# A change to a kernel

A Trainium2 kernel in raw Bass. Each change is traced through the code before it is run; then its result is given, and at the end why.

## The inputs

From the reference program:

~~~python
kernel_name = 'mk_decoder_postln_d1_seqx_r4_9bcf09'
~~~

The reference program's inputs, by name, type and shape:

~~~text
x: float32 [8, 256, 256]
ctx_1024: float32 [8, 120, 256]
L0_attn_Wq: float32 [4, 256, 256]
L0_attn_Wk: float32 [4, 256, 256]
L0_attn_Wv: float32 [4, 256, 256]
L0_attn_Wo: float32 [4, 256, 256]
L0_attn_bo: float32 [4, 256]
L0_attn_ln1_g: float32 [4, 256]
L0_attn_ln1_b: float32 [4, 256]
L0_attn_W1: float32 [4, 256, 1024]
L0_attn_b1: float32 [4, 1024]
L0_attn_W2: float32 [4, 1024, 256]
L0_attn_b2: float32 [4, 256]
L0_attn_ln2_g: float32 [4, 256]
L0_attn_ln2_b: float32 [4, 256]
L0_xattn_Wq: float32 [256, 1024]
L0_xattn_Wkv: float32 [256, 2048]
L0_xattn_Wout: float32 [1024, 256]
L0_xattn_bout: float32 [256]
L0_ffn_fc1_A: float32 [64, 256, 64]
L0_ffn_fc1_B: float32 [64, 64, 1024]
L0_ffn_fc2_A: float32 [64, 1024, 64]
L0_ffn_fc2_B: float32 [64, 64, 256]
L0_ffn_fc1_logits: float32 [64]
L0_ffn_fc2_logits: float32 [64]
~~~

## The kernel

This version passes the check below. Parts that the changes do not touch are left out, as marked.

~~~python
from contextlib import ExitStack
import concourse.bass as bass
from concourse import mybir
F32 = mybir.dt.float32
F32R = mybir.dt.float32r
BF16 = mybir.dt.bfloat16
I32 = mybir.dt.int32
ALU = mybir.AluOpType
ACT = mybir.ActivationFunctionType
AX_X = mybir.AxisListType.X
P = 128
B, T, D = 8, 256, 256
DC = D // P
DEPTH = 4
FF = 4 * D
# ... lines 16 to 19 left out
TILES = 4
TOK = TILES * P
ITEMS = B * T // TOK
# ... lines 23 to 31 left out
def build(nc, x_in, Wq, Wk, Wv, Wo, bo, ln1_g, ln1_b, W1, b1, W2, b2, ln2_g, ln2_b,
          ctx_in, Wkv, Wout, bout, fc1_A, fc1_B, fc2_A, fc2_B, fc1_logits, fc2_logits, out):
    with ExitStack() as ctx:
        def sb(name, shape, dt=F32):
            return ctx.enter_context(nc.sbuf_tensor(name, shape, dt))
        def sem(name):
            return ctx.enter_context(nc.semaphore(name))
        x = sb("x", [P, ITEMS * TILES, D])
        wa = sb("wa", [P, 2, DC, 768], F32R)
        wo = sb("wo", [P, 2, DC, D], F32R)
        w1 = sb("w1", [P, 2, DC, FF], F32R)
# ... lines 43 to 50 stand in the diff
        b1_rows = sb("b1_rows", [DEPTH * FC, P])
        slot_mark = sb("slot_mark", [P, 2])
        loaded_mark = sb("loaded_mark", [P, ITEMS * TILES])
        ident = sb("ident", [P, P])
# ... lines 55 to 59 left out
        xt = [sb("xt1", [P, 2, DC, TOK], F32R), sb("xt2", [P, 2, DC, TOK], F32R)]
        ht = sb("ht", [P, 2, FC, TOK], F32R)
        scratch = sb("scratch", [P, 9760])
        v8 = scratch[:, 0:1056].rearrange("p (t h e) -> p t h e", t=TILES, h=2 * NH)
        qk = scratch[:, 1056:2080].rearrange("p (t d) -> p t d", t=TILES)
        qexp = scratch[:, 2080:2592].rearrange("p (t d) -> p t d", t=TILES)
        qf = scratch[:, 2080:2592]
        kexp = scratch[:, 2592:3104].rearrange("p (t d) -> p t d", t=TILES)
        qnt = scratch[:, 3104:3616]
# ... lines 69 to 74 stand in the diff
        wvt = scratch[:, 2048:4096].rearrange("p (j i) -> p j i", j=FC)
        wout_raw = raw_a[:, :, :].rearrange("p c n -> p (c n)").rearrange("p (j n) -> p j n", j=FC)
        ctxt = raw_a[:, :, :].rearrange("p c (b t) -> p c b t", b=B)
        wv_raw = raw_f[:, :].rearrange("p (c n) -> p c n", c=DC)
        big_raw = scratch[:, 4096:8192].rearrange("p (r n) -> p r n", r=4)
        small_raw = raw_f[:, 1024:2048].rearrange("p (r n) -> p r n", r=4)
        ctx_mean = sb("ctx_mean", [P, DC, B])
        tstats, tmv = sb("tstats", [P, TILES, 6]), sb("tmv", [P, TILES, 2])
        tvar, trstd = sb("tvar", [P, TILES]), sb("trstd", [P, TILES])
        top = scratch[0:PRIMS, 8736:9760]
# ... lines 85 to 94 left out
        mv = [sb("mv1", [P, TILES, 2]), sb("mv2", [P, TILES, 2])]
        var = [sb("var1", [P, TILES]), sb("var2", [P, TILES])]
        rstd = [sb("rstd1", [P, TILES]), sb("rstd2", [P, TILES])]
# ... lines 98 to 103 left out
        wvo = ctxn[:, :, :, :].rearrange("p b t n -> p (b t n)")[:, 0:512].rearrange("p (c n) -> p c n", c=DC)
# ... lines 105 to 107 left out
        at = sb("at", [P, 2, DC, TOK], F32R)
        big = [[buf[:, i, :, :].rearrange("p c n -> p (c n)") for i in range(2)] for buf in (at, xt[0])]
        small = [[kt[:, i, D * r:D * r + D] for i in range(2)] for r in range(2)]
# ... lines 111 to 119 left out
        x_loaded = [sem(f"x_loaded{p}") for p in range(ITEMS)]
        raw_a_loaded, raw_w1_loaded, raw_w2_loaded = sem("raw_a_loaded"), sem("raw_w1_loaded"), sem("raw_w2_loaded")
        vec_a_loaded, vec_f_loaded, b1_loaded = sem("vec_a_loaded"), sem("vec_f_loaded"), sem("b1_loaded")
        const_step, const_ready, zero_ready = sem("const_step"), sem("const_ready"), sem("zero_ready")
        wa_hi, wa_ready, wo_hi, wo_ready = sem("wa_hi"), sem("wa_ready"), sem("wo_hi"), sem("wo_ready")
        w1_hi, w1_ready, w2_hi, w2_ready = sem("w1_hi"), sem("w1_ready"), sem("w2_hi"), sem("w2_ready")
        ln_stats = [sem("ln1_stats"), sem("ln2_stats")]
# ... lines 127 to 133 stand in the diff
        xt_hi = [sem("xt1_hi"), sem("xt2_hi")]
        xt_lo = [sem("xt1_lo"), sem("xt2_lo")]
        qk_psum, q_hi, k_hi, q_lo, k_lo = sem("qk_psum"), sem("q_hi"), sem("k_hi"), sem("q_lo"), sem("k_lo")
        tok_psum, tok_out = sem("tok_psum"), sem("tok_out")
        qmax_done, qsub_done, qexp_done, kexp_done = sem("qmax_done"), sem("qsub_done"), sem("qexp_done"), sem("kexp_done")
        qsum_done, qrec_done, qn_done, krelu_done, kf_done = (
            sem("qsum_done"), sem("qrec_done"), sem("qn_done"), sem("krelu_done"), sem("kf_done"))
        qnt_psum, qnt_out, ctx_psum, kcum_done, krec_done, ctxn_done, lin_psum, lin_hi, lin_lo = (
            sem("qnt_psum"), sem("qnt_out"), sem("ctx_psum"), sem("kcum_done"), sem("krec_done"),
            sem("ctxn_done"), sem("lin_psum"), sem("lin_hi"), sem("lin_lo"))
        s_psum, smax_done, nmax_done, exp_done = sem("s_psum"), sem("smax_done"), sem("nmax_done"), sem("exp_done")
        pt_psum, pt_out_act, pt_out_dve, pv_psum, prec_done, aloc_done = (
            sem("pt_psum"), sem("pt_out_act"), sem("pt_out_dve"), sem("pv_psum"), sem("prec_done"), sem("aloc_done"))
        al_psum, al_hi, al_lo, wo_psum, res1 = sem("al_psum"), sem("al_hi"), sem("al_lo"), sem("wo_psum"), sem("res1")
        h_psum, gelu_done, h_hi, h_lo, y_psum, res2 = (
            sem("h_psum"), sem("gelu_done"), sem("h_hi"), sem("h_lo"), sem("y_psum"), sem("res2"))
        top_wcol_psum = sem("top_wcol_psum")
        b1_turn = sem("b1_turn")
        stored, b1_psum, b1_ready = sem("stored"), sem("b1_psum"), sem("b1_ready")
        logits_loaded, top_const, top_step, top_exp, top_sum, top_w, top_idx, top_wcol, index_ready = (
            sem(n) for n in ("logits_loaded", "top_const", "top_step", "top_exp", "top_sum", "top_w", "top_idx",
                             "top_wcol", "index_ready"))
        x0_loaded, wv_loaded, wout_loaded, ctx_loaded, bout_loaded = (
            sem(n) for n in ("x0_loaded", "wv_loaded", "wout_loaded", "ctx_loaded", "bout_loaded"))
        big_loaded = [sem(f"big_loaded{r}") for r in range(4)]
        small_loaded = [sem(f"small_loaded{r}") for r in range(4)]
        t_sum, t_stats, t_mv, t_var, t_rstd, t_norm, t_bout = (
            sem(n) for n in ("t_sum", "t_stats", "t_mv", "t_var", "t_rstd", "t_norm", "t_bout"))
        wvt_psum, wvt_out, wvo_psum, wvo_out, ctxt_psum, ctxt_out, ctx_sum, ctxt_ready, cross_psum, cross_added = (
            sem(n) for n in ("wvt_psum", "wvt_out", "wvo_psum", "wvo_out", "ctxt_psum", "ctxt_out", "ctx_sum",
                             "ctxt_ready", "cross_psum", "cross_added"))
        at_psum, big_hi, big_lo, small_hi, small_lo, pair_done, comp_hi, comp_lo = (
            sem(n) for n in ("at_psum", "big_hi", "big_lo", "small_hi", "small_lo", "pair_done", "comp_hi", "comp_lo"))
        f_xt_psum, f_xt_hi, f_xt_lo, f_h_psum, f_gelu, f_h_hi, f_h_lo, f_y_psum, f_res = (
            sem(n) for n in ("f_xt_psum", "f_xt_hi", "f_xt_lo", "f_h_psum", "f_gelu", "f_h_hi", "f_h_lo", "f_y_psum",
# ... lines 169 to 171 left out
        def slot(p):
            return slice(TILES * p, TILES * p + TILES)
        def w1_part(k):
            c, s = k // 2, k % 2
            def dst(i):
                return w1[:, i, c, :].rearrange("q (m p) -> q p m", p=P)[:, 64 * s:64 * s + 64, :]
            return dst, A[:, k, :].rearrange("q (p m) -> q p m", m=FC)
# ... lines 179 to 182 left out
        def w2_part(k):
            def dst(i):
                return w2[:, i, 2 * k:2 * k + 2, :].rearrange("p m n -> p (m n)")
            return dst, A[:, k, :]
        def load_a(sp, l, first=False):
            if not first:
                sp.wait_ge(wo_ready, l)
            for i, (w, lo, hi, at_col) in enumerate((
                    (Wq, 0, P, 0), (Wk, 0, P, P), (Wv, 0, D, 2 * P), (Wq, P, D, 4 * P), (Wk, P, D, 5 * P),
                    (Wo, 0, D, 6 * P))):
                src = w[bass.ds(l, 1)].rearrange("a (c p) n -> p (a c) n", p=P)[:, :, lo:hi]
                sp.dma_start(raw_a[:, :, at_col:at_col + hi - lo], src).then_inc(raw_a_loaded, 16)
        def load_w1(sp, l, first=False):
            if not first:
                sp.wait_ge(w2_ready, l)
            sp.dma_start(raw_f[:, :].rearrange("p (c n) -> p c n", c=DC),
                         W1[bass.ds(l, 1)].rearrange("a (c p) n -> p (a c) n", p=P)).then_inc(raw_w1_loaded, 16)
        def load_w2(sp, l):
            sp.wait_ge(w1_ready, l + 1)
# ... lines 202 to 214 stand in the diff
            sp.dma_start(x[:, slot(0), :], x_in[0:2].rearrange("b (s p) d -> p (b s) d", p=P)).then_inc(x_loaded[0], 16)
            load_vec(sp, 0, 0)
            load_a(sp, 0, first=True)
            for p in range(1, ITEMS):
                sp.dma_start(x[:, slot(p), :],
                             x_in[2 * p:2 * p + 2].rearrange("b (s p) d -> p (b s) d", p=P)).then_inc(x_loaded[p], 16)
            sp.dma_start(b1_rows[:, :], b1.rearrange("l (m p) -> (l m) p", p=P)).then_inc(b1_loaded, 16)
            for f, lg in enumerate((fc1_logits, fc2_logits)):
                sp.dma_start(lrow[:, f, :], lg.rearrange("(a n) -> a n", a=1).broadcast_to([PRIMS, PRIMS])).then_inc(logits_loaded, 16)
                sp.dma_start(lcol[:, f:f + 1], lg.rearrange("(p o) -> p o", o=1)).then_inc(logits_loaded, 16)
            load_w1(sp, 0, first=True)
            load_vec(sp, 0, 1)
            load_w2(sp, 0)
            with sp.Fori(0, DEPTH - 1) as l:
                load_a(sp, l + 1)
                load_w1(sp, l + 1)
                load_vec(sp, l + 1, 0, 4 * l + 3)
                load_vec(sp, l + 1, 1, 4 * l + 3)
                load_w2(sp, l + 1)
# ... lines 234 to 240 stand in the diff
            sp.wait_ge(wo_psum, 16 * DEPTH)
            sp.dma_start(ctx_raw, ctx_in.rearrange("b t d -> t b d")).then_inc(ctx_loaded, 16)
            sp.wait_ge(wvt_psum, 4)
            sp.wait_ge(index_ready, 1)
            def load_pair(f, g, kk, r, peel):
# ... lines 246 to 248 left out
                for j in range(2):
                    k = sp.value_load(index[0:1, bass.ds(f * TOPK + 2 * kk + j, 1)], min_val=0, max_val=PRIMS - 1)
                    rows = slice(RANK * j, RANK * j + RANK)
                    if f == 0:
                        sp.dma_start(small_raw[:, r, :].rearrange("p (c n) -> p c n", c=DC)[:, :, rows],
                                     fc1_A[bass.ds(k, 1)].rearrange("a (c p) r -> p (a c) r", p=P)).then_inc(small_loaded[r], 16)
                        sp.dma_start(big_raw[rows, r, :],
                                     fc1_B[bass.ds(k, 1)].rearrange("a r n -> (a r) n")).then_inc(big_loaded[r], 16)
                    else:
                        sp.dma_start(big_raw[:, r, :].rearrange("p (m n) -> p m n", m=FC)[:, :, rows],
                                     fc2_A[bass.ds(k, 1)].rearrange("a (p m) r -> p (a m) r", p=P)).then_inc(big_loaded[r], 16)
                        sp.dma_start(small_raw[rows, r, :],
# ... lines 261 to 267 stand in the diff
            sp.dma_start(x0, x_in.rearrange("b (s p) d -> p (b s) d", p=P)).then_inc(x0_loaded, 16)
            with sp.Fori(1, PAIRS // 4) as i:
                for r in range(4):
# ... lines 271 to 274 left out
            for p in range(ITEMS - 1):
                sp.wait_ge(t_norm, 2 * ITEMS + p + 1)
                sp.dma_start(out[2 * p:2 * p + 2].rearrange("b (s p) d -> p (b s) d", p=P), x[:, slot(p), :]).then_inc(stored, 16)
# ... lines 278 to 282 left out
        def split(pool, dst, src, hi_sem, ready, l):
            one = ones[:, :].broadcast_to([P, 2048]) if len(src.shape) == 2 else ones[:, :].rearrange(
                "p (a o) -> p a o", a=1).broadcast_to(list(src.shape))
            pool.tensor_tensor(dst[0], src, one, ALU.mult).then_inc(hi_sem, 1)
            pool.wait_ge(hi_sem, l + 1)
            pool.tensor_tensor(dst[1], src, dst[0].bitcast(F32), ALU.subtract).then_inc(ready, 1)
        def split_wa(pool, l, n=None):
            pool.wait_ge(raw_a_loaded, 96 * (l + 1))
            if n is not None:
                pool.wait_ge(tok_psum, 4 * n + 4)
            split(pool, [wa[:, i] for i in range(2)], raw_a[:, :, 0:768], wa_hi, wa_ready, l)
        def split_wo(pool, l, n=None):
            pool.wait_ge(raw_a_loaded, 96 * (l + 1))
            if n is not None:
                pool.wait_ge(wo_psum, 4 * n + 4)
            split(pool, [wo[:, i] for i in range(2)], raw_a[:, :, 768:1024], wo_hi, wo_ready, l)
        def split_w1(pool, l, n=None):
            pool.wait_ge(raw_w1_loaded, 16 * (l + 1))
            if n is not None:
                pool.wait_ge(h_psum, FC * n + FC)
            split(pool, [w1[:, i].rearrange("p c n -> p (c n)") for i in range(2)], raw_f[:, :], w1_hi, w1_ready, l)
        def split_w2(pool, l, n=None):
            pool.wait_ge(raw_w2_loaded, 16 * (l + 1))
            if n is not None:
                pool.wait_ge(y_psum, 4 * n + 4)
            split(pool, [w2[:, i].rearrange("p c n -> p (c n)") for i in range(2)], raw_f[:, :], w2_hi, w2_ready, l)
# ... lines 309 to 318 stand in the diff
            for h in range(NH):
                r = slice(E * h, E * h + E)
                last = pool.tensor_tensor(qm[r, 1, h, :], qf[r, :], qm[r, 0, h, :].bitcast(F32), ALU.subtract)
            last.then_inc(q_lo, 1)
            pool.wait_ge(q_lo, n + 1)
        def pool_h_lo(pool, n, m):
            pool.wait_ge(h_hi, FC * n + m + 1)
            pool.tensor_tensor(ht[:, 1, m, :], hf[:, m % 2, :], ht[:, 0, m, :].bitcast(F32),
                               ALU.subtract).then_inc(h_lo, 1)
        @block.gpsimd
        def _(pool):
# ... lines 330 to 359 left out
                               pattern=[[-1, PRIMS]], channel_multiplier=1).then_inc(top_const, 1)
            split_wa(pool, 0)
            pool.wait_ge(zero_ready, 1)
# ... lines 363 to 369 stand in the diff
                n = 4 * l + p + 1
# ... lines 371 to 384 stand in the diff
                if not mlp:
                    split_w2(pool, 0)
                if nxt:
# ... lines 388 to 390 left out
                    if not mlp:
# ... lines 392 to 397 left out
            step(0, -1, False, mlp=False)
            with pool.Fori(0, DEPTH - 1) as l:
                for p in range(ITEMS):
                    step(l, p, False)
            for p in range(ITEMS):
                step(DEPTH - 1, p, True)
# ... lines 404 to 408 left out
            for p in range(ITEMS):
                pool.wait_ge(res2, RES2_0 + 16 * (DEPTH - 1) + 4 * (p + 1))
                pool.tensor_tensor(x[:, slot(p), :], x[:, slot(p), :], x0[:, slot(p), :], ALU.add).then_inc(t_sum, 1)
            pool.wait_ge(bout_loaded, 16)
            for p in range(ITEMS):
                inverse_std(p)
                pool.wait_ge(t_norm, p + 1)
                pool.tensor_tensor(x[:, slot(p), :], x[:, slot(p), :],
                                   vec_a[:, 0:1, :].broadcast_to([P, TILES, D]), ALU.add).then_inc(t_bout, 1)
            for p in range(ITEMS):
                inverse_std(ITEMS + p)
            for p in range(ITEMS):
                for m in range(FC):
                    pool.wait_ge(f_h_hi, FC * p + m + 1)
                    pool.tensor_tensor(f_ht(p, 1, m), hf[:, m % 2, :], f_ht(p, 0, m).bitcast(F32),
                                       ALU.subtract).then_inc(f_h_lo, 1)
                if p:
# ... lines 426 to 432 stand in the diff
            dve.wait_ge(ln_stats[i], n + 1)
            dve.memset(carrier[:, 0:1], 0.0)
            for t in range(TILES):
                last = dve.bn_aggr(mv[i][:, t, :], stats[i][:, t, :])
# ... lines 437 to 462 stand in the diff
        def heads(ap):
            return ap.rearrange("p t (h e) -> p t h e", h=NH)
        def over_e(ap):
            return ap.rearrange("p t (h o) -> p t h o", o=1).broadcast_to([P, TILES, NH, E])
        def dve_features(dve, n):
# ... lines 468 to 472 left out
            dve.tensor_tensor(heads(qexp[:, :, :]), heads(q), over_e(qmax[:, :, :]), ALU.subtract).then_inc(qsub_done, 1)
        def dve_features2(dve, n):
# ... lines 475 to 478 left out
            dve.scalar_tensor_tensor(out=kexp[:, :, :], in0=kexp[:, :, :], scalar=1.0, in1=k,
                                     op0=ALU.min, op1=ALU.add).then_inc(kf_done, 1)
            dve.wait_ge(qexp_done, n + 1)
            dve.tensor_reduce(qsum[:, :, :], heads(qexp[:, :, :]), AX_X, ALU.add).then_inc(qsum_done, 1)
# ... lines 483 to 485 left out
            dve.tensor_tensor(heads(qexp[:, :, :]), heads(qexp[:, :, :]), over_e(qsum[:, :, :]),
                              ALU.mult).then_inc(qn_done, 1)
        def dve_ctx(dve, n, b):
            dve.wait_ge(ctx_psum, 2 * n + b + 1)
            ps = A[:, 1 - b, 0:3 * NH * HB].rearrange("p (j h e) -> p j h e", j=3, h=NH)
            dve.tensor_scalar(kcum[:, b, :], ps[:, :, 0, E], 1e-6, None, ALU.add).then_inc(kcum_done, 1)
# ... lines 492 to 494 left out
            for j in range(3):
                last = dve.scalar_tensor_tensor(
                    out=ctxn[:, b, j, :].rearrange("p (h e) -> p h e", h=NH), in0=ps[:, j, :, 0:E],
                    scalar=kcum[:, b, j:j + 1], in1=headmask[:, :, :], op0=ALU.mult, op1=ALU.mult)
# ... lines 499 to 501 left out
        def dve_lin_lo(dve, n):
            dve.wait_ge(lin_hi, n + 1)
            lo(dve, later_buckets(at[:, 1, 1, :]), later_buckets(A[:, 1, :]),
               later_buckets(at[:, 0, 1, :])).then_inc(lin_lo, 1)
        def dve_max(dve, n, b):
# ... lines 507 to 510 left out
            dve.tensor_scalar(smax[:, b, :, :], smax[:, b, :, :], -SCALE, None, ALU.mult).then_inc(nmax_done, 1)
# ... lines 512 to 515 left out
        def dve_aloc(dve, n, b):
# ... lines 517 to 520 left out
            dve.tensor_tensor(aloc[:, 2 * b:2 * b + 2, :].rearrange("p t (h e) -> p (t h) e", h=NH), ps[:, :, 0:E],
                              psum_r[:, :].rearrange("p (w o) -> p w o", o=1).broadcast_to([P, 8, E]),
                              ALU.mult).then_inc(aloc_done, 1)
        def dve_al_lo(dve, n):
            dve.wait_ge(al_hi, n + 1)
            lo(dve, at[:, 1, 0, :], A[:, 0, :], at[:, 0, 0, :]).then_inc(al_lo, 1)
        def dve_res1(dve, n, p):
            dve.wait_ge(biased[0], n + 1)
            for t in range(TILES):
                dve.wait_ge(wo_psum, 4 * n + t + 1)
                xs = x[:, TILES * p + t, :]
                dve.tensor_tensor(xs, A[:, (2, 3, 0, 1)[t], 0:D], xs, ALU.add).then_inc(res1, 1)
# ... lines 533 to 536 left out
        def dve_res2(dve, n, p, t):
# ... lines 538 to 541 left out
            dve.tensor_tensor(xs, F[:, t % 2, 0:D], xs, ALU.add).then_inc(res2, 1)
        @block.vector
        def _(dve):
            dve.memset(qm[:, :, :, :].bitcast(F32), 0.0)
            for i in range(2):
# ... lines 547 to 553 stand in the diff
                    dve.memset(loaded_mark[:, TILES * p + t:TILES * p + t + 1], 0.0).then_inc(res2, 1)
            def top_k():
                dve.wait_ge(logits_loaded, 64)
                dve.wait_ge(top_const, 5)
                dve.tensor_copy(places[:, :], places_i[:, :])
                dve.tensor_copy(own[:, :], own_i[:, :])
                for f in range(2):
                    dve.scalar_tensor_tensor(out=tie[:, f, :], in0=lrow[:, f, :], scalar=lcol[:, f:f + 1],
                                             in1=earlier[:, :], op0=ALU.is_equal, op1=ALU.mult)
                dve.tensor_reduce(lmax[:, :], lrow[:, :, :], AX_X, ALU.max).then_inc(top_step, 1)
                dve.wait_ge(top_step, 1)
                dve.tensor_scalar(lmax[:, :], lmax[:, :], -1.0, None, ALU.mult).then_inc(top_step, 1)
                for f in range(2):
                    last = dve.scalar_tensor_tensor(out=beats[:, f, :], in0=lrow[:, f, :], scalar=lcol[:, f:f + 1],
                                                    in1=tie[:, f, :], op0=ALU.is_gt, op1=ALU.add)
                last.then_inc(top_step, 1)
                dve.wait_ge(top_step, 3)
                dve.tensor_reduce(rank[:, :], beats[:, :, :], AX_X, ALU.add).then_inc(top_step, 1)
                dve.wait_ge(top_step, 4)
                dve.wait_ge(top_exp, 1)
                dve.scalar_tensor_tensor(out=lexp[:, :], in0=rank[:, :], scalar=TOPK - 0.5, in1=lexp[:, :],
                                         op0=ALU.is_lt, op1=ALU.mult).then_inc(top_step, 1)
# ... lines 576 to 581 left out
                dve.tensor_tensor(lw[:, :], lexp[:, :], lsum[:, :], ALU.mult).then_inc(top_step, 1)
                dve.wait_ge(top_step, 8)
                for f in range(2):
                    last = dve.tensor_scalar(lw_wide[:, f, :], ones64[:, :], lw[:, f:f + 1], None, ALU.mult)
                last.then_inc(top_w, 1)
                dve.wait_ge(top_idx, 1)
                dve.tensor_copy(index[:, :], F[0:1, 1, 64:64 + 2 * TOPK]).then_inc(index_ready, 1)
                dve.wait_ge(top_wcol_psum, 1)
                for j in range(2):
                    rows = slice(RANK * j, RANK * j + RANK)
# ... lines 592 to 598 stand in the diff
                last.then_inc(t_stats, 1)
            def norm_var(q, p, tiles=range(TILES)):
                dve.wait_ge(t_stats, q + 1)
                dve.memset(carrier[:, 0:1], 0.0)
# ... lines 603 to 606 left out
                dve.tensor_scalar(tvar[:, tiles[0]:tiles[-1] + 1], tmv[:, tiles[0]:tiles[-1] + 1, 1], EPS, None,
                                  ALU.add).then_inc(t_var, 1)
            def norm_scale(q, p, tiles=range(TILES)):
                dve.wait_ge(t_rstd, q + 1)
                for t in tiles:
                    xs = x[:, bass.ds(TILES * p + t, 1), :].rearrange("p a d -> p (a d)")
                    last = dve.tensor_scalar(xs, xs, tmv[:, t, 0:1], trstd[:, t:t + 1], ALU.subtract, ALU.mult)
# ... lines 614 to 618 left out
            def context():
                dve.wait_ge(wvo_psum, 2)
                for c in range(DC):
# ... lines 622 to 626 left out
                dve.tensor_reduce(ctx_mean[:, :, :], ctxt[:, :, :, 0:NKV], AX_X, ALU.add).then_inc(ctx_sum, 1)
                dve.wait_ge(ctx_sum, 1)
                for c in range(DC):
                    last = dve.tensor_scalar(ctxt[:, c, :, NKV:CB],
                                             ctx_mean[:, c, :].rearrange("p (b o) -> p b o", o=1).broadcast_to([P, B, CB - NKV]),
                                             1.0 / NKV, None, ALU.mult)
                last.then_inc(ctxt_ready, 1)
            def pair_lo(f, kk, j):
                g, r, raw = PAIRS * f + kk, j % 2, j % 4
                w = wcol[:, f, bass.ds(kk, 1)]
                bank = A[:, 4:6, :] if f == 0 or r else F[:, :, :]
                bank = bank.rearrange("p s n -> p (s n)")
                if f == 0:
                    dve.wait_ge(big_hi, g + 1)
                    dve.scalar_tensor_tensor(out=big[r][1], in0=big_raw[:, raw, :], scalar=w, in1=big[r][0].bitcast(F32),
                                             op0=ALU.mult, op1=ALU.subtract).then_inc(big_lo, 1)
                    dve.wait_ge(small_hi, g + 1)
                    lo(dve, small[r][1], A[:, 4 + r, 0:D], small[r][0]).then_inc(small_lo, 1)
                else:
                    dve.wait_ge(small_hi, g + 1)
                    dve.scalar_tensor_tensor(out=small[r][1], in0=small_raw[:, raw, :], scalar=w,
                                             in1=small[r][0].bitcast(F32), op0=ALU.mult, op1=ALU.subtract).then_inc(small_lo, 1)
                    dve.wait_ge(big_hi, g + 1)
                    for s in range(2):
                        half = slice(512 * s, 512 * s + 512)
                        last = lo(dve, big[r][1][:, half], bank[:, half], big[r][0][:, half])
                    last.then_inc(big_lo, 1)
            def pairs_lo(f, first, count, q, p):
                pair_lo(f, first, 2)
                norm_stats(q, p)
                pair_lo(f, first + 1, 3)
                norm_var(q, p)
                for j in range(2, count):
                    pair_lo(f, first + j, 2 + j)
                norm_scale(q, p)
            def composed(dst, src, k):
                dve.wait_ge(comp_hi, k + 1)
                lo(dve, dst(1), src, dst(0)).then_inc(comp_lo, 1)
            def step(l, p, last, mlp=True):
                n = 4 * l + p + 1
# ... lines 667 to 673 stand in the diff
                def y_add(t):
                    if mlp:
                        dve_res2(dve, n - 1, p, t)
                if attn:
# ... lines 678 to 684 stand in the diff
                    dve_features2(dve, n)
                    dve_max(dve, n, 0)
                h_hi(0, 1, 2, 3)
# ... lines 688 to 697 left out
                else:
                    pair_lo(0, 1, 1)
                if nxt:
# ... lines 701 to 707 stand in the diff
                    dve_pt(dve, n, 0)
                    dve_max(dve, n, 1)
                    dve_aloc(dve, n, 0)
                y_add(2)
# ... lines 712 to 724 stand in the diff
                for p in range(ITEMS):
                    step(l, p, False)
            for p in range(ITEMS):
                step(DEPTH - 1, p, True)
# ... lines 729 to 732 left out
            for u in range(2 * ITEMS):
# ... lines 734 to 739 left out
                dve.tensor_tensor(xs, A[:, CROSS_BANKS[u], :], xs, ALU.add).then_inc(cross_added, 1)
# ... lines 741 to 746 left out
            def f_xt_lo_part(p):
                for c in range(DC):
                    dve.wait_ge(f_xt_hi, 2 * p + c + 1)
                    xb = xt[(p + 1) % 2]
                    lo(dve, xb[:, 1, c, :], f_xt_bank(p, c), xb[:, 0, c, :]).then_inc(f_xt_lo, 1)
            def f_add(p, t):
                xs = x[:, TILES * p + t, :]
                dve.wait_ge(f_y_psum, TILES * p + t + 1)
                dve.tensor_tensor(xs, A[:, t, 0:D], xs, ALU.add).then_inc(f_res, 1)
# ... lines 756 to 772 left out
            for b in range(2):
                for t in (2 * b, 2 * b + 1):
                    f_add(ITEMS - 1, t)
                dve.wait_ge(f_res, TILES * (ITEMS - 1) + 2 * b + 2)
# ... lines 777 to 784 stand in the diff
        def act_qk_hi(act, n):
            for h in range(NH):
                r = slice(E * h, E * h + E)
                last = act.activation(qm[r, 0, h, :], A[r, 4, :], ACT.Copy)
            last.then_inc(q_hi, 1)
            act.wait_ge(qk_psum, 2 * n + 2)
            act.activation(kt[:, 0, :], A[:, 5, :], ACT.Copy).then_inc(k_hi, 1)
        def act_tok(act, n, t):
            act.wait_ge(tok_psum, 4 * n + t + 1)
            ps = A[:, (2, 3, 0, 1)[t], :]
            act.activation(v8[:, t, :, 0:E], ps[:, 0:2 * P].rearrange("p (h e) -> p h e", e=E), ACT.Copy)
            act.activation(qk[:, t, :], ps[:, 2 * P:4 * P], ACT.Copy).then_inc(tok_out, 1)
# ... lines 797 to 801 left out
        def act_qnt(act, n):
            act.wait_ge(qnt_psum, n + 1)
            act.activation(qnt[:, :], A[:, 0, :], ACT.Copy).then_inc(qnt_out, 1)
        def act_lin_hi(act, n):
            act.wait_ge(lin_psum, n + 1)
            act.activation(later_buckets(at[:, 0, 1, :]), later_buckets(A[:, 1, :]), ACT.Copy).then_inc(lin_hi, 1)
        def act_exp(act, n, b):
            act.wait_ge(nmax_done, 2 * n + b + 1)
            for h in range(NH):
                for w, (a, z) in enumerate(((0, P), (P, 3 * P))):
                    last = act.activation(prob[:, h, a:z], A[:, 2 + h, a:z], ACT.Exp, bias=smax[:, b, w, h:h + 1],
                                          scale=SCALE)
            last.then_inc(exp_done, 1)
        def act_pt(act, n, b):
            act.wait_ge(pt_psum, 6 * n + 3 * b + 1)
            act.activation(pt[:, 0, :], A[:, 0, :], ACT.Copy).then_inc(pt_out_act, 1)
        def act_al_hi(act, n):
            act.wait_ge(al_psum, n + 1)
            act.activation(at[:, 0, 0, :], A[:, 0, :], ACT.Copy).then_inc(al_hi, 1)
        def act_b1(act, l):
            act.activation(b1_now[:, :], b1c[:, bass.ds(l * FC, FC)], ACT.Copy).then_inc(b1_turn, 1)
            act.wait_ge(b1_turn, l + 1)
        def act_gelu(act, n, m, l):
            act.wait_ge(h_psum, FC * n + m + 1)
            act.wait_ge(h_lo, FC * n + m + 1)
            act.activation(hf[:, m % 2, :], F[:, m % 2, :], ACT.Gelu,
                           bias=b1_now[:, m:m + 1]).then_inc(gelu_done, 1)
        @block.scalar
        def _(act):
# ... lines 831 to 835 left out
            def pair_hi(f, kk, j, peel):
                g, r, raw = PAIRS * f + kk, j % 2, j % 4
                w = wcol[:, f, bass.ds(kk, 1)]
# ... lines 839 to 841 left out
                if not peel:
                    act.wait_ge(pair_done, g - 1)
                    act.activation(carrier[:, 1 + r:2 + r], ones[:, :], ACT.Copy)
                if f == 0:
                    act.activation(big[r][0], big_raw[:, raw, :], ACT.Copy, scale=w).then_inc(big_hi, 1)
                    act.wait_ge(at_psum, g + 1)
                    act.activation(small[r][0], A[:, 4 + r, 0:D], ACT.Copy).then_inc(small_hi, 1)
                else:
                    act.activation(small[r][0], small_raw[:, raw, :], ACT.Copy, scale=w).then_inc(small_hi, 1)
# ... lines 851 to 854 left out
            def step(l, p, last, mlp=True):
# ... lines 856 to 864 left out
                if not attn:
                    for k in range(4):
                        act.wait_ge(wvt_psum, k + 1)
                        act.activation(wvt[:, 2 * k:2 * k + 2, :].rearrange("p j i -> p (j i)"),
                                       A[:, WVT_BANKS[k], :], ACT.Copy).then_inc(wvt_out, 1)
# ... lines 870 to 873 left out
                else:
                    for c in range(DC):
                        act.wait_ge(wvo_psum, c + 1)
                        act.activation(wvo[:, c, :], A[:, 4 + c, 0:D], ACT.Copy).then_inc(wvo_out, 1)
# ... lines 878 to 906 left out
            act.activation(b1c[:, :], F[:, 0, 0:DEPTH * FC], ACT.Copy).then_inc(b1_ready, 1)
# ... lines 908 to 922 left out
            for k in range(4):
                dst, src = w1_part(k)
                act.activation(dst(0), src, ACT.Copy).then_inc(comp_hi, 1)
# ... lines 926 to 928 left out
            def f_xt_hi_part(p):
                for c in range(DC):
                    act.wait_ge(f_xt_psum, 2 * p + c + 1)
                    act.activation(xt[(p + 1) % 2][:, 0, c, :], f_xt_bank(p, c), ACT.Copy).then_inc(f_xt_hi, 1)
            f_xt_hi_part(0)
            act.wait_ge(pair_done, 2 * PAIRS)
            for k in range(4):
                dst, src = w2_part(k)
                act.activation(dst(0), src, ACT.Copy).then_inc(comp_hi, 1)
# ... lines 938 to 945 left out
        def pe_xt(pe, i, n):
            pe.wait_ge(ln_ready[i], n + 1)
            for c in range(DC):
                for t in range(TILES):
                    last = pe.transpose(xt_bank(i, c)[:, P * t:P * t + P], xh[i][:, t, P * c:P * c + P], ident[:, :])
                last.then_inc(xt_psum[i], 1)
# ... lines 952 to 956 left out
        def pe_qk(pe, n, l, i):
            if i == 0:
                pe.wait_ge(xt_lo[0], 2 * n + 2)
                pe.wait_ge(wa_ready, l + 1)
            product(pe, A[:, 4 + i, :], lambda a, c: wa[:, a, c, P * i:P * i + P],
                    lambda b, c: xt[0][:, b, c, :]).then_inc(qk_psum, 1)
# ... lines 963 to 1047 left out
        def pe_h(pe, n, m, l, first=False):
            if m == 0:
                pe.wait_ge(xt_lo[1], 2 * n + 2)
# ... lines 1051 to 1053 left out
            product(pe, F[:, m % 2, :], lambda a, c: w1[:, a, c, P * m:P * m + P],
                    lambda b, c: xt[1][:, b, c, :]).then_inc(h_psum, 1)
# ... lines 1056 to 1069 left out
        def _(pe):
# ... lines 1071 to 1089 left out
            def context():
                pe.wait_ge(wv_loaded, 16)
                pe.wait_ge(res1, 16 * DEPTH)
# ... lines 1093 to 1147 left out
            def compose(f):
# ... lines 1149 to 1154 left out
                if f == 0:
                    pe.wait_ge(res2, RES2_0 + 16 * DEPTH)
# ... lines 1157 to 1161 left out
            def step(l, p, last, mlp=True):
# ... lines 1163 to 1165 left out
                la = l + 1 if p == ITEMS - 1 else l
# ... lines 1167 to 1231 left out
            pe.transpose(F[:, 0, 0:DEPTH * FC], b1_rows[:, :], ident[0:DEPTH * FC, 0:DEPTH * FC]).then_inc(b1_psum, 1)
# ... lines 1233 to 1271 left out
            def f_h(p, m):
# ... lines 1273 to 1276 left out
                product(pe, F[:, m % 2, :], lambda a, c: w1[:, a, c, P * m:P * m + P],
                        lambda b, c: xt[(p + 1) % 2][:, b, c, :]).then_inc(f_h_psum, 1)
# ... lines 1279 to 1321 left out
~~~

## The check

Each version is built for the chip and then run in the instruction-level simulator with its race detector on. The run must end, and the outputs must be finite and agree with the reference within bounds. A version can fail by a data race, a semaphore race, a deadlock, NaN or inf, wrong values, a read of memory that it has not written, or a refusal by the build. The simulator fills memory that was never written with NaN and refuses most reads of bytes that still belong to an earlier tile. The race detector takes semaphore waits and drains, with what follows from them, as order. Queue order serves between TensorE's matmuls and transposes, except in the row-tile case below; on another engine it does not order a compute instruction's write after an earlier compute instruction's read, whatever the distance. It also counts as data races, when nothing orders them, two engines on one PSUM bank and 32-partition quadrant, reads included; two matmuls from different row tiles of one tiling mode into one bank and quadrant; and two Pool instructions in which different Q7 cores both read or both write the same 16 partitions, the cores being counted from each operand's start partition. A wait on an engine's compute instruction covers its earlier compute instructions. Most reads of SBUF or PSUM bytes last written under another tensor's name are refused, padding included.

## Change 1, to the kernel above

~~~diff
--- before.py
+++ after.py
@@ -43,8 +43,9 @@
         w2 = sb("w2", [P, 2, FC, D], F32R)
         raw_a = sb("raw_a", [P, DC, 1024])
         raw_f = sb("raw_f", [P, 2048])
-        vec_a = sb("vec_a", [P, 3, D])
-        vec_f = sb("vec_f", [P, 3, D])
+        vec_a = sb("vec_a", [P, 1, D])
+        vec_f = sb("vec_f", [P, 1, D])
+        gain = [sb("gain1", [P, 2, DC]), sb("gain2", [P, 2, DC])]
         b1c = sb("b1c", [P, DEPTH * FC])
         b1_now = sb("b1_now", [P, FC])
         carrier = sb("carrier", [P, 3])
@@ -69,6 +70,7 @@
         prob = scratch[:, 3616:5152].rearrange("p (h k) -> p h k", h=NH)
         pt = scratch[:, 5152:6688].rearrange("p (r k) -> p r k", r=3)
         xh = [scratch[:, a:a + 1024].rearrange("p (t d) -> p t d", t=TILES) for a in (6688, 7712)]
+        z = [scratch[:, a:a + 1024].rearrange("p (c t) -> p c t", c=DC) for a in (6688, 7712)]
         hf = scratch[:, 8736:9760].rearrange("p (s t) -> p s t", s=2)
         x0 = scratch[:, 0:4096].rearrange("p (t d) -> p t d", d=D)
         ctx_raw = scratch[0:NKV, 0:2048].rearrange("p (b n) -> p b n", b=B)
@@ -127,7 +129,7 @@
         ln_mv = [sem("ln1_mv"), sem("ln2_mv")]
         ln_var = [sem("ln1_var"), sem("ln2_var")]
         ln_rstd = [sem("ln1_rstd"), sem("ln2_rstd")]
-        ln_xhat = [sem("ln1_xhat"), sem("ln2_xhat")]
+        ln_z = [sem("ln1_z"), sem("ln2_z")]
         ln_ready = [sem("ln1_ready"), sem("ln2_ready")]
         biased = [sem("bo_added"), sem("b2_added")]
         xt_psum = [sem("xt1_psum"), sem("xt2_psum")]
@@ -202,13 +204,15 @@
             sp.dma_start(raw_f[:, :].rearrange("p (c n) -> p c n", c=FC),
                          W2[bass.ds(l, 1)].rearrange("a (c p) n -> p (a c) n", p=P)).then_inc(raw_w2_loaded, 16)
         def load_vec(sp, l, which, n=None):
-            dst, src, loaded = ((vec_a, (ln1_g, ln1_b, bo), vec_a_loaded), (vec_f, (ln2_g, ln2_b, b2), vec_f_loaded))[which]
+            dst, src, bias, loaded = ((vec_a, (ln1_g, ln1_b), bo, vec_a_loaded), (vec_f, (ln2_g, ln2_b), b2, vec_f_loaded))[which]
+            if n is not None:
+                sp.wait_ge(ln_z[which], DC * n + DC)
+            for i, s in enumerate(src):
+                sp.dma_start(gain[which][:, i, :], s[bass.ds(l, 1)].rearrange("a (c p) -> p (a c)", p=P),
+                             allow_slow_non_contiguous=True).then_inc(loaded, 16)
             if n is not None:
                 sp.wait_ge(biased[which], n + 1)
-                sp.wait_ge(ln_ready[which], n + 1)
-            for i, s in enumerate(src):
-                row = s[bass.ds(l, 1)]
-                sp.dma_start(dst[:, i, :], row.broadcast_to([P, D])).then_inc(loaded, 16)
+            sp.dma_start(dst[:, 0, :], bias[bass.ds(l, 1)].broadcast_to([P, D])).then_inc(loaded, 16)
         block = ctx.enter_context(nc.Block())
         @block.sync
         def _(sp):
@@ -234,7 +238,6 @@
             sp.wait_ge(wo_ready, DEPTH)
             sp.dma_start(wout_raw, Wout.rearrange("(j p) n -> p j n", p=P)).then_inc(wout_loaded, 16)
             sp.wait_ge(biased[0], 4 * DEPTH)
-            sp.wait_ge(ln_ready[0], 4 * DEPTH)
             sp.dma_start(vec_a[:, 0, :], bout.rearrange("(a n) -> a n", a=1).broadcast_to([P, D])).then_inc(bout_loaded, 16)
             sp.wait_ge(w2_ready, DEPTH)
             sp.dma_start(wv_raw, Wkv.rearrange("(c p) n -> p c n", p=P)[:, :, 1024:2048]).then_inc(wv_loaded, 16)
@@ -261,7 +264,7 @@
                                      fc2_B[bass.ds(k, 1)].rearrange("a r n -> (a r) n")).then_inc(small_loaded[r], 16)
             for r in range(4):
                 if r == 2:
-                    sp.wait_ge(xt_psum[1], 8 * DEPTH)
+                    sp.wait_ge(xt_lo[1], 8 * DEPTH)
                 load_pair(0, r, r, r, True)
             sp.wait_ge(wvo_psum, 2)
             sp.wait_ge(ctxt_psum, 4)
@@ -309,10 +312,11 @@
         def pool_rstd(pool, i, n):
             pool.wait_ge(ln_var[i], n + 1)
             pool.tensor_tensor(rstd[i][:, :], var[i][:, :], minus_half[:, :], ALU.pow).then_inc(ln_rstd[i], 1)
-        def pool_bias(pool, i, n, p):
-            vec = (vec_a, vec_f)[i]
+        def pool_bias(pool, i, n, p, l):
+            vec, loaded = ((vec_a, vec_a_loaded), (vec_f, vec_f_loaded))[i]
             pool.wait_ge(ln_ready[i], n + 1)
-            pool.tensor_tensor(x[:, slot(p), :], x[:, slot(p), :], vec[:, 2:3, :].broadcast_to([P, TILES, D]),
+            pool.wait_ge(loaded, 48 * (l + 1))
+            pool.tensor_tensor(x[:, slot(p), :], x[:, slot(p), :], vec[:, 0:1, :].broadcast_to([P, TILES, D]),
                                ALU.add).then_inc(biased[i], 1)
         def pool_q_lo(pool, n):
             pool.wait_ge(q_hi, n + 1)
@@ -363,7 +367,7 @@
             pool.wait_ge(top_const, 5)
             pool.wait_ge(wa_ready, 1)
             pool_q_lo(pool, 0)
-            pool_bias(pool, 0, 0, 0)
+            pool_bias(pool, 0, 0, 0, 0)
             split_wo(pool, 0)
             split_w1(pool, 0)
             def step(l, p, last, mlp=True):
@@ -371,14 +375,14 @@
                 attn = not (last and p == ITEMS - 1)
                 nxt = not (last and p >= ITEMS - 2)
                 if mlp:
-                    pool_bias(pool, 1, n - 1, p)
+                    pool_bias(pool, 1, n - 1, p, l)
                     for m in range(FC):
                         pool_h_lo(pool, n - 1, m)
                 if p == ITEMS - 2 and not last:
                     split_wa(pool, l + 1, n)
                 if nxt:
                     pool_rstd(pool, 0, n + 1)
-                    pool_bias(pool, 0, n + 1, (p + 2) % ITEMS)
+                    pool_bias(pool, 0, n + 1, (p + 2) % ITEMS, l + 1 if p >= ITEMS - 2 else (0 if not mlp else l))
                 if p == ITEMS - 1 and not last:
                     split_wo(pool, l + 1, n - 1)
                     split_w1(pool, l + 1, n - 1)
@@ -426,7 +430,7 @@
                     inverse_std(2 * ITEMS + p - 1)
             for b in range(2):
                 inverse_std(3 * ITEMS - 1 + b, slice(2 * b, 2 * b + 2))
-        def ln(dve, i, n, p, l):
+        def ln(dve, i, n, p):
             for t in range(TILES):
                 last = dve.bn_stats(stats[i][:, t, :], x[:, TILES * p + t, :])
             last.then_inc(ln_stats[i], 1)
@@ -437,26 +441,26 @@
             last.then_inc(ln_mv[i], 1)
             dve.wait_ge(ln_mv[i], n + 1)
             dve.tensor_scalar(var[i][:, :], mv[i][:, :, 1], EPS, None, ALU.add).then_inc(ln_var[i], 1)
-            vec, loaded = ((vec_a, vec_a_loaded), (vec_f, vec_f_loaded))[i]
-            dve.wait_ge(loaded, 48 * (l + 1))
+            dve.wait_ge(ln_rstd[i], n + 1)
+            if type(n) is not int or n:
+                dve.wait_ge(xt_lo[i], DC * n)
             for t in range(TILES):
-                last = dve.scalar_tensor_tensor(out=xh[i][:, t, :], in0=x[:, TILES * p + t, :], scalar=mv[i][:, t, 0:1],
-                                                in1=vec[:, 0, :], op0=ALU.subtract, op1=ALU.mult)
-            last.then_inc(ln_xhat[i], 1)
-            dve.wait_ge(ln_rstd[i], n + 1)
-            dve.wait_ge(ln_xhat[i], n + 1)
-            for t in range(TILES):
-                last = dve.scalar_tensor_tensor(out=xh[i][:, t, :], in0=xh[i][:, t, :], scalar=rstd[i][:, t:t + 1],
-                                                in1=vec[:, 1, :], op0=ALU.mult, op1=ALU.add)
+                last = dve.tensor_scalar(xh[i][:, t, :], x[:, TILES * p + t, :], mv[i][:, t, 0:1], rstd[i][:, t:t + 1],
+                                         ALU.subtract, ALU.mult)
             last.then_inc(ln_ready[i], 1)
         def lo(dve, dst, src, hi):
             return dve.tensor_tensor(dst, src, hi.bitcast(F32), ALU.subtract)
         def xt_bank(i, c):
             return (A[:, 2 + c, :], F[:, c, :])[i]
-        def dve_xt_lo(dve, i, n):
+        def dve_xt(dve, i, n, l):
+            dve.wait_ge((vec_a_loaded, vec_f_loaded)[i], 48 * (l + 1))
+            dve.wait_ge(xt_psum[i], DC * n + DC)
             for c in range(DC):
-                dve.wait_ge(xt_hi[i], 2 * n + c + 1)
-                lo(dve, xt[i][:, 1, c, :], xt_bank(i, c), xt[i][:, 0, c, :]).then_inc(xt_lo[i], 1)
+                dve.tensor_scalar(z[i][:, c, :], xt_bank(i, c), gain[i][:, 0, c:c + 1], gain[i][:, 1, c:c + 1],
+                                  ALU.mult, ALU.add).then_inc(ln_z[i], 1)
+            for c in range(DC):
+                dve.wait_ge(xt_hi[i], DC * n + c + 1)
+                lo(dve, xt[i][:, 1, c, :], z[i][:, c, :], xt[i][:, 0, c, :]).then_inc(xt_lo[i], 1)
         def dve_k_lo(dve, n):
             dve.wait_ge(k_hi, n + 1)
             lo(dve, kt[:, 1, :], A[:, 5, :], kt[:, 0, :]).then_inc(k_lo, 1)
@@ -547,7 +551,7 @@
                 last = dve.memset(at[:, i, 1, :].bitcast(F32), 0.0)
             last.then_inc(zero_ready, 1)
             dve.wait_ge(x_loaded[0], 16)
-            ln(dve, 0, 0, 0, 0)
+            ln(dve, 0, 0, 0)
             for p in range(ITEMS):
                 dve.wait_ge(x_loaded[p], 16)
                 for t in range(TILES):
@@ -592,7 +596,7 @@
                     last = dve.tensor_copy(wcol[rows, :, :], F[rows, 1, 128 + 32 * j:160 + 32 * j].rearrange(
                         "p (f k) -> p f k", f=2))
                 last.then_inc(top_wcol, 1)
-            dve_xt_lo(dve, 0, 0)
+            dve_xt(dve, 0, 0, 0)
             def norm_stats(q, p, tiles=range(TILES)):
                 for t in tiles:
                     last = dve.bn_stats(tstats[:, t, :], x[:, bass.ds(TILES * p + t, 1), :].rearrange("p a d -> p (a d)"))
@@ -667,7 +671,6 @@
                 pa = (p + 1) % ITEMS
                 attn = not (last and p == ITEMS - 1)
                 nxt = not (last and p >= ITEMS - 2)
-                la = l + 1 if p == ITEMS - 1 else l
                 def h_hi(*chunks):
                     for m in chunks if mlp else ():
                         dve_h_hi(dve, n - 1, m)
@@ -678,7 +681,7 @@
                     dve_k_lo(dve, n)
                     dve_features(dve, n)
                 if mlp:
-                    dve_xt_lo(dve, 1, n - 1)
+                    dve_xt(dve, 1, n - 1, l)
                 if not attn:
                     context()
                 if attn:
@@ -701,7 +704,7 @@
                     if not mlp:
                         dve.wait_ge(x_loaded[1], 16)
                     dve.wait_ge(res2, 4 * (n + 1) + 4)
-                    ln(dve, 0, n + 1, (pa + 1) % ITEMS, l + 1 if p >= ITEMS - 2 else l)
+                    ln(dve, 0, n + 1, (pa + 1) % ITEMS)
                 y_add(0)
                 y_add(1)
                 if attn:
@@ -712,13 +715,13 @@
                 if attn:
                     dve_pt(dve, n, 1)
                 if nxt:
-                    dve_xt_lo(dve, 0, n + 1)
+                    dve_xt(dve, 0, n + 1, l + 1 if p >= ITEMS - 2 else (0 if not mlp else l))
                 y_add(3)
                 if attn:
                     dve_aloc(dve, n, 1)
                     dve_al_lo(dve, n)
                     dve_res1(dve, n, pa)
-                    ln(dve, 1, n, pa, la)
+                    ln(dve, 1, n, pa)
             step(0, -1, False, mlp=False)
             top_k()
             with dve.Fori(0, DEPTH - 1) as l:
@@ -777,8 +780,8 @@
                 norm(3 * ITEMS - 1 + b, ITEMS - 1, range(2 * b, 2 * b + 2))
         def act_xt_hi(act, i, n):
             for c in range(DC):
-                act.wait_ge(xt_psum[i], 2 * n + c + 1)
-                act.activation(xt[i][:, 0, c, :], xt_bank(i, c), ACT.Copy).then_inc(xt_hi[i], 1)
+                act.wait_ge(ln_z[i], DC * n + c + 1)
+                act.activation(xt[i][:, 0, c, :], z[i][:, c, :], ACT.Copy).then_inc(xt_hi[i], 1)
         def act_q_copy(act, n):
             act.wait_ge(qk_psum, 2 * n + 1)
             act.activation(qf, A[:, 4, :], ACT.Copy)
~~~

### Trace

1. The hunks, in order.
- `vec_a`, `vec_f` shrink from `[P, 3, D]` to `[P, 1, D]`; `gain[0..1]`, `[P, 2, DC]`, are new.
- `z[i]` is a new `(c t)` view of the scratch columns of `xh[i]` (6688 and 7712).
- The semaphores `ln_xhat` become `ln_z`.
- `load_vec` loads gain and shift per partition, then one bias row, with split waits.
- The `bout` load drops its `ln_ready[0]` wait.
- The `r == 2` load waits on `xt_lo[1]` instead of `xt_psum[1]`.
- `pool_bias` takes `l`, waits on the vector load and reads row 0.
- `ln` becomes one `tensor_scalar` per tile; `dve_xt` builds `z` from PSUM and then the low part.
- `act_xt_hi` reads `z` after `ln_z`.
- Call sites gain or lose `l`.

2. Space. Two vectors lose 2 x 256 x 4 = 2048 bytes each, 4096 together; the two gains need 16 bytes each. `z` costs nothing. The total falls.

3. Indices and algebra. `"a (c p) -> p (a c)"` gives `gain[p, i, c] = s[128c + p]`. The transpose of `xh[i][:, t, P*c:P*c+P]` puts feature 128c+p on partition p and tokens 128t.. along the bank. So `gain[i][:, 0, c:c+1]` multiplies the right feature and `gain[i][:, 1, c:c+1]` adds its shift. `ln` gives (x - mean) * rstd, so z is the old normalized value, transposed. `z[i][:, c, :]` has 512 columns, equal to `xt_bank(i, c)`. No value changes beyond rounding.

4. Operands. `tensor_scalar` with one PSUM input and two `[P,1]` fp32 scalars has a single tensor stream, and both scalars share a dtype. The Trainium skill's PSUM page limits VectorE to one PSUM tensor input, which holds. ACT now reads SBUF and writes F32R as before. `lo` has two SBUF inputs, `z` and `xt`, both from partition 0, so the different-quadrant hang does not arise. The gain DMA is 256 four-byte elements, slow but small; its flag names exactly that. Whether the builder knows the keyword cannot be read from the printed lines.

5. Does `z` overwrite `xh` while PE still transposes? `dve.wait_ge(xt_psum[i], DC * n + DC)` precedes both z writes. At n=0 it needs 2, both groups, and each group's increment is on its last transpose. A write of chunk 0 covers tiles 0 and 1 of xh for both c, and the wait for both c is what makes that safe. Closed.

6. Does the next `ln` overwrite `z` while it is read? `ln(dve, 0, n + 1, ...)` waits `xt_lo[0] >= DC*(n+1)`. At step p=-1, n=0, it needs 2; `dve_xt(dve, 0, 0, 0)` supplied 2 earlier. At l=1, p=1, n=6, `ln` of index 7 needs 14, supplied by indices 0..6, the last issued at the end of the preceding step. `ln(dve, 1, n, pa)` needs 2n, and `dve_xt(dve, 1, n - 1, l)` ran earlier in that step; with n=0 it is skipped as an int. Each `xt_lo` follows a wait on `xt_hi`, so the ACT read is ordered too. Under `Fori`, n is an expression and the first operand of the `or` is true. Closed.

7. Same-engine reads. The skill's VectorE page says queue order does not make a read after write safe. `mv` is covered by `ln_mv`, `rstd` by `ln_rstd`, and DVE's own z by `xt_hi`, which ACT raises only after `ln_z`. Closed.

8. PSUM banks. Only DVE now reads banks A[2..3] and F[0..1] after the transposes. `pe_h` and `pe_qk` wait `xt_lo` to 2n+2, which is after `ln_z`; release can only have become earlier. No ACT read collides.

9. Old contents of `xt`. ACT writes `xt[i][:, 0]` after `ln_z`, which follows `xt_psum` of the same n; matmuls that read the old `xt` precede those transposes on PE if they did so formerly. The new ordering is stronger than the old `xt_psum` one.

10. `vec` and `gain` reloads. For layer 1 the wait is `ln_z >= 2*3+2 = 8`, all four items read, then two gain DMAs. The bias DMA then waits `biased >= 4`, all four pool reads. `dve_xt` index 4 waits 96, as does `pool_bias` index 4 with `l + 1` at p=2. Indices 2 and 3 come from p=0 and p=1 with layer l; index 1 uses 0. The MLP side passes l for index 4l+p. All agree. Could layer 1 increments satisfy a layer 0 wait early? They issue only after `ln_z`, behind DVE's own wait for 48, so 48 was reached by layer 0's three loads. Closed.

11. Deadlock through these loads. Vector a of layer l+1 needs `biased[0]` index 4l+3, issued by Pool at p=1; its first use is at p=2. Vector f needs `biased[1]` and `ln_z[1]` of index 4l+3, both at p=3; first use is at p=0 of the next layer. `load_a` and `load_w1` come first on that queue with unchanged waits. Closed.

12. New edge DVE to ACT: `act_xt_hi` now stalls on `ln_z`. DVE reaches `dve_xt(1, n-1)` only after `dve_k_lo` and `dve_features`, which depend on ACT's `k_hi` and probably `tok_out`. If ACT placed `act_xt_hi` for index 1 ahead of those copies, a cycle would form. The ACT step order is left out, and so are the waits in `dve_features`. For i=0, the transposes reuse A[2] and A[3], which hold scores read by `act_exp`, so that copy has to come after both exps; `dve_pt` waits precede `dve_xt` without visibly needing a later ACT copy. In the final step attention is absent and `dve_xt` comes before `context()`. Nothing printed closes a cycle.

13. Reuse of scratch by `big_raw`. Rows 2 and 3 cover 6144..8192, overlapping both z regions. `sp.wait_ge(xt_lo[1], 8 * DEPTH)` is 32 = 2*16, the final `dve_xt(1, 15)`. It follows `dve_xt(0, 15)` on DVE, and ACT reads are covered via `xt_hi`. With the old `xt_psum` wait, z would have raced; the new one is right. Rows 0 and 1 end at 6144, below 6688.

14. `bout` into `vec_a[:, 0, :]`: the only printed remaining reader of the old row is `pool_bias`, covered by `biased[0] >= 16`. DVE reads `gain` instead, so the dropped `ln_ready` wait guarded nothing now left. `pool_bias` still writes x only after `ln_ready`, which follows every x read in `ln`.

15. Weighing. The riskiest new access is z over xh, closed by `dve.wait_ge(xt_psum[i], DC * n + DC)` and `dve.wait_ge(xt_lo[i], DC * n)`. The residual risk is a deadlock from the unseen ACT order, with a lesser one in the DMA keyword. The forecast is that the version passes.

Verdict before the run: it passes the check (chance of passing: 82 in 100).

### Result

The version passed the check. It also gave the right result on a Trainium2 chip.

## Why change 1 passed

A near version failed with a data race:

~~~text
RaceCondition: Single-core race (core 0)
WRITE(scratch) without proper synchronization with prior op READ(scratch) which is DVE instruction #1401, but this WRITE is only synchronized with DVE instructions through #1398. The current op is SDMA packets on HWDGE queue of SP (qSPDynamicHW) engines 0,1,2,3,4,5,6,7,8,9,10,11,12,13,14,15 (#82 on engine 0).
Prior Instruction I-2799 : DVE TensorTensor wait:S[xt2_hi]>=31 out=[dt.float32r@xt2_set+1024:[[2048, 128], [1, 512]]] in=[dt.float32@scratch_set+7712:[[9760, 128], [1, 512]], dt.float32@xt2_set:[[2048, 128], [1, 512]]] op=AluOpType.subtract  update:S[xt2_lo]++1
[cut]
~~~

From that version to this one:

~~~diff
--- before.py
+++ after.py
@@ -265,5 +265,5 @@
             for r in range(4):
                 if r == 2:
-                    sp.wait_ge(xt_psum[1], 8 * DEPTH)
+                    sp.wait_ge(xt_lo[1], 8 * DEPTH)
                 load_pair(0, r, r, r, True)
             sp.wait_ge(wvo_psum, 2)
@@ -431,5 +431,4 @@
             for b in range(2):
                 inverse_std(3 * ITEMS - 1 + b, slice(2 * b, 2 * b + 2))
-        first = 0
         def ln(dve, i, n, p):
             for t in range(TILES):
@@ -444,5 +443,5 @@
             dve.tensor_scalar(var[i][:, :], mv[i][:, :, 1], EPS, None, ALU.add).then_inc(ln_var[i], 1)
             dve.wait_ge(ln_rstd[i], n + 1)
-            if n is not first:
+            if type(n) is not int or n:
                 dve.wait_ge(xt_lo[i], DC * n)
             for t in range(TILES):
~~~

The riskiest point is the new lifetime of the scratch columns at 6688 and 7712. Before the change ACT and DVE read the transposed data from PSUM. Now `z[i]` lies in those scratch columns, and DVE's `lo` reads it last. `big_raw` rows 2 and 3 cover 6144 to 8192, so the fc1 loads land on both `z` views.

In the passing version `sp.wait_ge(xt_lo[1], 8 * DEPTH)` needs 32 increments, the last from `dve_xt` index 15, so it follows the final reads of `z`. That also orders ACT, whose copies raise `xt_hi` before `lo`.

The near version kept `xt_psum[1]`, which PE raises before DVE even writes `z`. Its message names a DVE subtract with wait `xt2_hi>=31` (2*15+0+1), reading scratch at 7712, which is `z[1]` chunk 0. The SP write is ordered only through DVE #1398, the read is #1401. The write's address is cut; row 3 (7168 to 8192) is the likely target.

In the kernel before the change `xt_psum[1]` was enough, because only PE's transposes read `xh` last. The rule, from the code and the message: a DMA into reused SBUF must be ordered after the last read, here by a wait on the last reader's semaphore. The other differing lines, `n is not first` against the type test, both skip the wait for integer 0.

The trace in hindsight. Step 13 decided it: it named the overlap of `big_raw` with both `z` views, the count 32 and the race under the old `xt_psum` wait, which the near run shows. Its recount holds: row 2 starts at 6144, and 8 * DEPTH equals 2*16. 

Step 12 rested on ACT's left-out step order and guessed "probably tok_out"; step 9 rested on left-out PE order. The pass settles the possible DVE-ACT cycle for this version, and also the doubt in step 4 about the `allow_slow_non_contiguous` keyword. The chip run gave the right result too.

To carry over. When an intermediate moves from PSUM into reused scratch, find the DMA that overwrites those columns later and check that its wait now covers the new last reader, not only the earlier producer.
